# A change to a kernel

A Trainium2 kernel in raw Bass. Each change is traced through the code before it is run; then its result is given, and at the end why.

## The inputs

From the reference program:

~~~python
kernel_name = 'mk_adaln_d2_jaxref_r8_429ca6'
~~~

The reference program's inputs, by name, type and shape:

~~~text
L0_attn_x: float32 [32, 256, 128]
L0_attn_w_q: float32 [128, 128]
L0_attn_w_k: float32 [128, 128]
L0_attn_w_v: float32 [128, 128]
L0_attn_g_q: float32 [8]
L0_attn_g_k: float32 [8]
L0_attn_w_o: float32 [128, 128]
L0_attn_b_o: float32 [128]
L0_attn_gamma: float32 [128]
L0_attn_beta: float32 [128]
L0_ffn_controller: float32 [128, 32, 4]
L0_ffn_f1: float32 [128, 32, 4, 32]
L0_ffn_bias: float32 [32, 4, 32]
L0_ffn_f2: float32 [32, 4, 32, 128]
L0_c: float32 [32, 128]
L0_wmod: float32 [128, 768]
L1_attn_Wq: float32 [128, 128]
L1_attn_bq: float32 [128]
L1_attn_Wk: float32 [128, 128]
L1_attn_bk: float32 [128]
L1_attn_Wv: float32 [128, 128]
L1_attn_bv: float32 [128]
L1_attn_Wo: float32 [128, 128]
L1_attn_bo: float32 [128]
L1_ffn_w1_w: float32 [512, 128]
L1_ffn_w1_s: float32 [512]
L1_ffn_w2_w: float32 [512, 128]
L1_ffn_w2_s: float32 [512]
L1_ffn_h1_w: float32 [512, 512]
L1_ffn_h1_s: float32 [512]
L1_ffn_h2_w: float32 [512, 512]
L1_ffn_h2_s: float32 [512]
L1_ffn_w3_w: float32 [128, 512]
L1_ffn_w3_s: float32 [128]
L1_c: float32 [32, 128]
L1_wmod: float32 [128, 768]
~~~

## The kernel

This version passes the check below. Parts that the changes do not touch are left out, as marked.

~~~python
from contextlib import ExitStack
import numpy as np
import concourse.bass as bass
from concourse import mybir
# ... lines 5 to 10 stand in the diff
AX = mybir.AxisListType
P = 128
B = 32
T = 256
D = 128
TT = T // P
H = 16
HD = D // H
G = 4
MOD = 6 * D
LN_EPS = 1e-5
CHUNKS = 8
UNIT = 257
UNIT_PAD = 260
ROW_CA0, ROW_SA0, ROW_GA0, ROW_GABO0, ROW_CB0, ROW_SB0, ROW_GB0, ROW_GA1, ROW_GABO1 = range(9)
ROWS = 9
SA, CA, GA, SB, CB, GB = range(6)
NORM_FLOOR = 1e-24
SPLIT_SCALE = 64.0
COLLAPSE, SHARPNESS = 0.27, 15.0
# ... lines 31 to 36 stand in the diff
    eng.wait_ge(sem, n)
def stepped(eng, first, last, pair_first, pair_count, step):
    for b in range(first, pair_first):
        step(b, b % 2)
    with eng.Fori(0, pair_count) as i:
        step(i * 2 + pair_first, pair_first % 2)
        step(i * 2 + (pair_first + 1), (pair_first + 1) % 2)
    for b in range(pair_first + 2 * pair_count, last + 1):
        step(b, b % 2)
def setup_phase(nc, ctx, dram, sbuf, psum):
    def sem(name):
        return dram["semaphores"].enter_context(nc.semaphore(name))
# ... lines 49 to 57 left out
    rows = ctx.enter_context(nc.sbuf_tensor("rows", [B, ROWS, D], F32))
    sign = ctx.enter_context(nc.sbuf_tensor("sign", [B, 3, D], F32))
    size = ctx.enter_context(nc.sbuf_tensor("size", [B, 3, D], F32))
# ... lines 61 to 65 left out
    mod_ps = psum[0:B, 0:4 * 512].rearrange("b (l n) -> b l n", l=2)
    col_ps = psum[:, 4 * 512:4 * 512 + 5 * B].rearrange("p (j b) -> p j b", j=5)
    cols = [CA, SA, CB, SB, GB]
    with nc.Block() as block:
        @block.sync
        def _(sp):
            for layer in range(2):
                sp.dma_start(cond[:, layer, :], dram["condT"][layer]).then_inc(cond_loaded, 16)
            for layer in range(2):
                sp.dma_start(wmod[:, layer, :], dram["wmod"][layer]).then_inc(wmod_loaded, 16)
                sp.dma_start(bo_rows[:, layer, :], dram["bo"][layer].partition_broadcast(B)).then_inc(wmod_loaded, 16)
# ... lines 77 to 79 left out
            sp.dma_start(dram["table"], rows[:, :, :]).then_inc(table_stored, 16)
# ... lines 81 to 87 left out
        def _(pe):
# ... lines 89 to 94 left out
            for j, part in enumerate(cols):
# ... lines 96 to 103 left out
        def _(dve):
# ... lines 105 to 114 left out
            for row, layer, which, plus in ((ROW_CA0, 0, CA, 1.0), (ROW_SA0, 0, SA, 0.0),
                                            (ROW_CB0, 0, CB, 1.0), (ROW_SB0, 0, SB, 0.0)):
                nc.vector.tensor_scalar(rows[:, row, :], part(layer, which), plus, None, ALU.add)
# ... lines 118 to 125 left out
            for n, (layer, which) in enumerate(gates):
                nc.vector.scalar_tensor_tensor(out=size[:, n, :], in0=part(layer, which), scalar=0.25, in1=minus[:, n, :],
# ... lines 128 to 131 left out
            for n, row in enumerate((ROW_GA0, ROW_GB0, ROW_GA1)):
                nc.vector.scalar_tensor_tensor(out=rows[:, row, :], in0=sign[:, n, :], scalar=-1.0,
                                               in1=size[:, n, :], op0=ALU.add, op1=ALU.mult)
# ... lines 135 to 137 left out
            nc.vector.tensor_tensor(rows[:, ROW_GABO0, :], rows[:, ROW_GA0, :], bo_rows[:, 0, :], ALU.mult)
            nc.vector.tensor_tensor(rows[:, ROW_GABO1, :], rows[:, ROW_GA1, :], bo_rows[:, 1, :],
                                    ALU.mult).then_inc(rows_ready, 1)
def attention_0(nc, ctx, dram, sbuf, psum):
    numbers = []
    def sem(name):
        s = ctx.enter_context(nc.semaphore("a0_" + name))
        numbers.append(s.num)
        return s
    def sb(name, shape, dt=F32):
        return ctx.enter_context(nc.sbuf_tensor("a0_" + name, shape, dt))
    X, ident, ident16 = sbuf["X"], sbuf["ident"], sbuf["ident16"]
# ... lines 150 to 211 left out
    with nc.Block() as block:
        @block.sync
        def _(sp):
# ... lines 215 to 234 left out
            for dst, src in dram["experts_loads"]:
                sp.dma_start(dst, src).then_inc(dram["experts_loaded"], 16)
            stepped(sp, 0, B - 1, 4, 12, step)
        @block.tensor
        def _(pe):
# ... lines 240 to 289 left out
            def scores(b, p, c):
# ... lines 291 to 295 left out
                for kb in range(TT):
                    for r in range(2):
                        rows = slice(32 * (r0 + r), 32 * (r0 + r) + 32)
# ... lines 299 to 349 left out
        def _(act):
# ... lines 351 to 368 left out
            def gT_out(n):
                act.wait_ge(gates_psum, n + 1)
                wait(act, oT_done, n)
                nc.scalar.copy(gT[:, :], PG).then_inc(gT_done, 1)
# ... lines 373 to 390 left out
        def _(pool):
# ... lines 392 to 398 left out
            def modulate(n, p):
# ... lines 400 to 402 left out
                nc.gpsimd.tensor_tensor(scaled[:, :, :], xhat[:, :, :],
                                        mod_norm[p][:, 0:1, :].broadcast_to([P, TT, D]), ALU.mult).then_inc(scaled_done, 1)
                pool.wait_ge(scaled_done, n + 1)
                wait(pool, turned, n)
                nc.gpsimd.tensor_tensor(h[:, :, :], scaled[:, :, :],
                                        mod_norm[p][:, 1:2, :].broadcast_to([P, TT, D]), ALU.add).then_inc(h_done, 1)
# ... lines 409 to 429 left out
        def _(dve):
            def statistics(n, src, stats, stats_done, t):
                ins = nc.vector.bn_stats(stats[:, t, :], src(t))
                if t == TT - 1:
                    ins.then_inc(stats_done, 1)
# ... lines 435 to 441 left out
            def standardise(n, src, dst, mom, rstd, rstd_done, done):
# ... lines 443 to 445 left out
                last.then_inc(done, 1)
# ... lines 447 to 475 left out
            def newton_step(n, k):
                if k == 1:
                    dve.wait_ge(norm2_done, n + 1)
                    ins = nc.vector.tensor_scalar(norm2c[:, :], norm2[:, :], NORM_FLOOR, (RSQRT_LEAD * SPLIT_SCALE) ** -2, ALU.max, ALU.mult)
                else:
                    dve.wait_ge(newton, n * RSQRT_STEPS + (k - 1))
                if k == 2:
                    ins = nc.vector.tensor_scalar(seed[:, :].bitcast(I32), norm2c[:, :].bitcast(I32), -0.5, RSQRT_MAGIC,
                                                  ALU.mult, ALU.add)
                if k == 3:
                    ins = nc.vector.tensor_tensor(nw[0][:, :], seed[:, :], seed[:, :], ALU.mult)
                if k == 4:
                    ins = nc.vector.tensor_tensor(nw[1][:, :], nw[0][:, :], norm2c[:, :], ALU.mult)
                if k == 5:
                    ins = nc.vector.scalar_tensor_tensor(out=nw[2][:, :], in0=nw[1][:, :], scalar=-10.0 / 3.0, in1=nw[1][:, :],
                                                         op0=ALU.add, op1=ALU.mult)
                if k == 6:
                    ins = nc.vector.scalar_tensor_tensor(out=nw[3][:, :], in0=nw[2][:, :], scalar=5.0, in1=seed[:, :],
                                                         op0=ALU.add, op1=ALU.mult)
                if k == 7:
                    ins = nc.vector.tensor_tensor(nw[4][:, :], nw[3][:, :], nw[3][:, :], ALU.mult)
                if k == 8:
                    ins = nc.vector.scalar_tensor_tensor(out=nw[5][:, :], in0=nw[4][:, :], scalar=-0.5 * RSQRT_LEAD ** 2, in1=norm2c[:, :],
                                                         op0=ALU.mult, op1=ALU.mult)
                if k == 9:
                    wait(dve, gate_in_done, n)
                    ins = nc.vector.scalar_tensor_tensor(out=rnorm[:, :], in0=nw[5][:, :], scalar=1.5, in1=nw[3][:, :],
                                                         op0=ALU.add, op1=ALU.mult)
                ins.then_inc(newton, 1)
# ... lines 505 to 625 left out
GT = 32
NE, NS_, NF = 32, 4, 32
SLOTS = NE * NS_
CB_ = 8
NCHUNK = B // CB_
CG = CB_ * T // GT
TG = P // GT
EB = 512 // CG
ROUNDS = NE // EB
HB = 4
def experts_0(nc, ctx, dram, sbuf, psum):
    def sem(name):
        return dram["semaphores"].enter_context(nc.semaphore("e_" + name))
    def sb(name, shape, dt=F32):
        return ctx.enter_context(nc.sbuf_tensor("e_" + name, shape, dt))
    X, ident, minus_half, eps = (sbuf[k] for k in ("X", "ident", "minus_half", "eps"))
    ctrl, f1, f2, bias, tie, first_row = sbuf["experts"]
    mod_norm = [sb(f"mod_norm{i}", [P, 2, D]) for i in range(HB)]
    gates = sb("gates", [P, CB_, D])
    stats, moments = sb("stats", [P, TT, 6]), sb("moments", [P, TT, 2])
    vareps, rstd = sb("vareps", [P, TT]), sb("rstd", [P, TT])
    centred = sb("centred", [P, TT, D])
    h = [sb(f"h{i}", [P, TT, D]) for i in range(HB)]
    hT_taken = [sb(f"hT_taken{i}", [P, 2 * T]) for i in range(2)]
    best = sb("best", [P, T // GT])
    takenT = sb("takenT", [P, 2 * CB_, T])
    slots = [sb(f"slots{i}", [P, SLOTS * CG]) for i in range(2)]
    inner = [sb(f"inner{i}", [P, EB, CG]) for i in range(2)]
    relued = [sb(f"relued{i}", [P, EB, CG]) for i in range(ROUNDS)]
# ... lines 655 to 667 stand in the diff
        sem, ("turned", "turned_done", "logits_psum", "best", "takenT"))
    sent_psum, sent_done, inner_psum, inner_done, relued_done = map(
        sem, ("sent_psum", "sent", "inner_psum", "inner", "relued"))
    given_psum, given_dve, given_act = map(sem, ("given_psum", "given_dve", "given_act"))
    turned_back, givenT_dve, givenT_act, out_psum, delta_done, x_done = map(
        sem, ("turned_back", "givenT_dve", "givenT_act", "out_psum", "delta", "x_done"))
    TB_ = CB_ * TT
    LAG = CB_ + 1
    STEPS = B + LAG + 1
    QUARTERS = range(4, 8)
    def front(n):
        return 0 <= n < B
# ... lines 680 to 692 stand in the diff
        return dram["table"][n:n + 1, row:row + count, :].rearrange("o r d -> (o r d)").partition_broadcast(P)
    with nc.Block() as block:
        @block.sync
        def _(sp):
            def load(n):
                wait(sp, mod_loaded, 16 * n)
                wait(sp, h_done, n - HB + 1)
                sp.dma_start(mod_norm[n % HB][:, :, :], rows_of(n, ROW_CB0, 2)).then_inc(mod_loaded, 16)
            def load_gates(m):
                wait(sp, delta_done, m * CB_)
                for j in range(CB_):
                    sp.dma_start(gates[:, j, :], rows_of(m * CB_ + j, ROW_GB0, 1)).then_inc(gates_loaded, 16)
            for n in range(HB):
                load(n)
            load_gates(0)
            for n in range(HB, B):
                if n % CB_ == 0 and n >= 3 * CB_:
                    load_gates(n // CB_ - 2)
                load(n)
            for m in range(NCHUNK - 2, NCHUNK):
                load_gates(m)
        @block.tensor
        def _(pe):
            def turn(i):
                wait(pe, turned_done, i)
                if front(i - 1):
                    wait(pe, takenT_done, i)
                    for t in range(TT):
                        last = nc.tensor.transpose(B_TAKEN[:, t * P:(t + 1) * P], takenT[:, (i - 1) % (2 * CB_), t * P:(t + 1) * P],
                                                   ident[:, :])
                if front(i):
                    wait(pe, h_done, i + 1)
                    for t in range(TT):
                        last = nc.tensor.transpose(B_HT[:, t * P:(t + 1) * P], h[i % HB][:, t, :], ident[:, :])
                last.then_inc(turned, 1)
            def score(i):
                wait(pe, turned_done, i + 1)
# ... lines 730 to 782 stand in the diff
                wait(pe, delta_done, m * CB_ + j)
                for t in range(TT):
                    q = j * TT + t
                    wait(pe, (givenT_dve, givenT_act)[q % 2], m * (TB_ // 2) + (q // 2 + 1))
                    for g in range(TG):
                        tokens = slice(t * P + GT * g, t * P + GT * (g + 1))
                        last = nc.tensor.matmul(B_OUT[GT * g:GT * (g + 1), t * D:(t + 1) * D],
                                                takenT[:, (m * CB_ + j) % (2 * CB_), tokens], givenT[q % 4][:, g, :],
# ... lines 791 to 796 stand in the diff
                if i <= B:
                    turn(i)
                if at in QUARTERS:
                    hand_back(before, 2 * (at - 4) + 1, min(i, B))
                if s in (0, 1):
# ... lines 802 to 831 stand in the diff
                wait(act, turned, i + 1)
                wait(act, logits_psum, i - 1)
                wait(act, sent_psum, i - 2)
                part = slice(0 if front(i) else T, 2 * T if front(i - 1) else T)
                nc.scalar.copy(hT_taken[i % 2][:, part], bank[0][:, part]).then_inc(turned_done, 1)
# ... lines 837 to 846 stand in the diff
                wait(act, given_psum, (m - 1) * ROUNDS + (r + 1))
                nc.scalar.activation(relued[r][:, :, :], inner[r % 2][:, :, :], ACT.Relu).then_inc(relued_done, 1)
            for i in range(STEPS):
                m, s = back(i)
                if i <= B:
                    front_out(i)
                if s in (0, 1):
                    relu(m, 2 * s)
                    relu(m, 2 * s + 1)
                if s in (2, 3):
                    results_out(act, nc.scalar.copy, given_act, m, 2 * (s - 2), 2)
                if s in QUARTERS:
                    turned_out(act, nc.scalar.copy, givenT_act, m, 4 * (s - 4) + 1)
                if front(i - 1):
                    sent_out(i - 1)
                if s in (2, 3):
                    results_out(act, nc.scalar.copy, given_act, m, 2 * (s - 2) + 1, 2)
                if s in QUARTERS:
                    turned_out(act, nc.scalar.copy, givenT_act, m, 4 * (s - 4) + 3)
        @block.gpsimd
        def _(pool):
# ... lines 868 to 873 left out
            def residual(n):
                wait(pool, delta_done, n + 1)
# ... lines 876 to 878 left out
            for i in range(STEPS):
                m, s = back(i)
                before, at = back(i - 1)
                if at in QUARTERS:
                    residual(before * CB_ + 2 * (at - 4) + 1)
                if s in QUARTERS:
                    residual(m * CB_ + 2 * (s - 4))
                if front(i + 3):
                    root(i + 3)
        @block.vector
        def _(dve):
            def centre(n):
# ... lines 891 to 902 left out
                wait(dve, mod_loaded, 16 * (n + 1))
                wait(dve, h_done, n)
                for t in range(TT):
                    last = nc.vector.scalar_tensor_tensor(out=centred[:, t, :], in0=X[:, n * TT + t, :], scalar=moments[:, t, 0:1],
                                                          in1=mod_norm[n % HB][:, 0, :], op0=ALU.subtract, op1=ALU.mult)
                last.then_inc(centred_done, 1)
            def modulate(n):
                wait(dve, centred_done, n + 1)
                wait(dve, rstd_done, n + 1)
                wait(dve, sent_psum, n - HB + 1)
                for t in range(TT):
                    last = nc.vector.scalar_tensor_tensor(out=h[n % HB][:, t, :], in0=centred[:, t, :], scalar=rstd[:, t:t + 1],
                                                          in1=mod_norm[n % HB][:, 1, :], op0=ALU.mult, op1=ALU.add)
                last.then_inc(h_done, 1)
            def choose(n):
                def by_group(ap):
                    return ap.rearrange("p (g t) -> p g t", t=GT)
                wait(dve, takenT_done, n)
                wait(dve, logits_psum, n + 1)
                nc.vector.tensor_reduce(best[:, :], by_group(B_SCORE), AX.X, ALU.max).then_inc(best_done, 1)
                wait(dve, best_done, n + 1)
                wait(dve, out_psum, n - 2 * CB_ + 1)
                nc.vector.tensor_tensor(by_group(takenT[:, n % (2 * CB_), :]), by_group(B_SCORE),
                                        best[:, :].unsqueeze(2).broadcast_to([P, T // GT, GT]), ALU.is_equal).then_inc(takenT_done, 1)
# ... lines 927 to 933 stand in the diff
                n = m * CB_ + j
                wait(dve, out_psum, n + 1)
                wait(dve, x_done, n - 1)
# ... lines 937 to 942 stand in the diff
                centre(n + 1)
            for i in range(STEPS):
                m, s = back(i)
                before, at = back(i - 1)
                if at in QUARTERS:
                    gate(before, 2 * (at - 4) + 1)
                if s in (0, 1):
                    add_bias(m, 2 * s)
                    add_bias(m, 2 * s + 1)
                if s in (2, 3):
                    results_out(dve, nc.vector.tensor_copy, given_dve, m, 2 * (s - 2), 0)
                if s in QUARTERS:
                    turned_out(dve, nc.vector.tensor_copy, givenT_dve, m, 4 * (s - 4))
                if front(i + 2):
                    modulate(i + 2)
                if front(i):
                    choose(i)
                if s in QUARTERS:
                    turned_out(dve, nc.vector.tensor_copy, givenT_dve, m, 4 * (s - 4) + 2)
                    gate(m, 2 * (s - 4))
                if front(i + 3):
                    centre(i + 3)
                if s in (2, 3):
                    results_out(dve, nc.vector.tensor_copy, given_dve, m, 2 * (s - 2) + 1, 0)
SMALL_SCORE = 40.0
STACK_ORDER = (1, 0, 3, 2)
def attention_1(nc, ctx, dram, sbuf, psum, with_max):
    def sem(name):
        key = "sem_" + name
        if key not in sbuf["a1"]:
            sbuf["a1"][key] = dram["semaphores"].enter_context(nc.semaphore("a1_" + name))
        return sbuf["a1"][key]
    def sb(name, shape, dt=F32):
        if name not in sbuf["a1"]:
            sbuf["a1"][name] = ctx.enter_context(nc.sbuf_tensor("a1_" + name, shape, dt))
        return sbuf["a1"][name]
    X, ident, minus_half, eps, modcol = (sbuf[k] for k in ("X", "ident", "minus_half", "eps", "modcol"))
# ... lines 980 to 990 left out
    sums, recip, heads_out_tok, oT = sb("sums", [P, 2 * T]), sb("recip", [P, TT * H]), sb("heads_tok", [P, TT * H, HD]), sb("oT", [P, T])
    delta, unread = sb("delta", [P, TT, D]), sb("unread", [P, 1])
    SC = [psum[:, 1024 * i:1024 * (i + 1)] for i in range(2)]
    PO = psum[:, 2048:2560]
    PT, PQ = psum[:, 2560:3072], psum[:, 3072:3584]
    PV = PT[:, T:2 * T]
    PP = psum[:, 3584:4096]
# ... lines 998 to 1003 left out
    sums_done, sums_turned, recip_done, heads_tok_done = map(sem, ("sums", "sums_turned", "recip", "heads_tok"))
    heads_turned, oT_done, projected, delta_done, x_biased, x_done = map(
# ... lines 1006 to 1012 left out
    def gate_rows(b):
# ... lines 1014 to 1016 left out
        return src.rearrange("o r d -> (o r d)").partition_broadcast(P)
# ... lines 1018 to 1028 left out
    def table(i, lo, hi):
        return rope[:, i, :, lo:hi].unsqueeze(2).broadcast_to([P, TT, 2 * H, hi - lo])
# ... lines 1031 to 1043 left out
    def tensor(pe):
# ... lines 1045 to 1075 left out
        def maxima(b, p):
# ... lines 1077 to 1079 left out
            for c in range(CHUNKS):
                t, r0, g0 = c // G, c // 2 % 2 * 2, c % 2 * 2
                wait(pe, rowmax_done, b * CHUNKS + (c - 1))
                for g in range(2):
                    for r in range(2):
                        rows = slice(32 * (r0 + r), 32 * (r0 + r) + 32)
# ... lines 1086 to 1094 left out
        def scores(b, p, c):
# ... lines 1096 to 1103 left out
            for kb in range(TT):
                for r in range(2):
                    rows = slice(32 * (r0 + r), 32 * (r0 + r) + 32)
# ... lines 1107 to 1124 left out
        def turn_sums(n):
            pe.wait_ge(sums_done, n + 1)
            wait(pe, delta_done, n)
# ... lines 1128 to 1182 left out
    def scalar(act):
        def stacks_out(n, p, k):
# ... lines 1185 to 1187 left out
            nc.scalar.copy(dst[:, 2:4, :].rearrange("p g k -> p (g k)"), PQ).then_inc(odd_out, 1)
        def oT_out(n):
            act.wait_ge(heads_turned, n + 1)
            wait(act, projected, n)
            nc.scalar.copy(oT[:, :], PP[:, 0:T]).then_inc(oT_done, 1)
        def prob(b, c):
            act.wait_ge(scores_ready, b * CHUNKS + (c + 1))
            wait(act, heads_done, b * G + (c // 2 - 1))
            nc.scalar.activation(probs[:, c % 4, :, :, :].rearrange("p r k q -> p (r k q)"), SC[c % 2], ACT.Exp,
                                 scale=float(np.float32(1.0) / np.sqrt(np.float32(HD))) / SPLIT_SCALE ** 2).then_inc(probs_ready, 1)
# ... lines 1198 to 1211 left out
    def gpsimd(pool):
# ... lines 1213 to 1219 left out
        def rotate(n):
            pool.wait_ge(qk_done, n + 1)
            wait(pool, rope_done, n)
            half = HD // 2
            nc.gpsimd.tensor_tensor(by_sin[:, :, :, 0:half], qk[:, :, :, half:HD], table(1, 0, half), ALU.mult)
            nc.gpsimd.tensor_tensor(by_sin[:, :, :, half:HD], qk[:, :, :, 0:half], table(1, half, HD), ALU.mult).then_inc(rope_products, 1)
# ... lines 1226 to 1242 left out
    def vector(dve):
# ... lines 1244 to 1265 left out
        def add_biases(n):
# ... lines 1267 to 1269 left out
            nc.vector.tensor_tensor(qk[:, :, :, :].rearrange("p t h d -> p t (h d)"), PQ.rearrange("p (t c) -> p t c", t=TT),
                                    bqk[:, :].unsqueeze(1).broadcast_to([P, TT, 2 * D]), ALU.add).then_inc(qk_done, 1)
# ... lines 1272 to 1308 left out
        def divide(n):
# ... lines 1310 to 1315 left out
            nc.vector.tensor_tensor(heads_out_tok[:, :, :], by_head[:, :, 0:HD],
                                    recip[:, :].unsqueeze(2).broadcast_to([P, TT * H, HD]), ALU.mult).then_inc(heads_tok_done, 1)
        def residual(n, p):
# ... lines 1319 to 1321 left out
            nc.vector.tensor_tensor(delta[:, :, :], PP[:, T:2 * T].rearrange("p (t d) -> p t d", t=TT),
                                    mod_gate[p][:, 0:1, :].broadcast_to([P, TT, D]), ALU.mult).then_inc(delta_done, 1)
            dve.wait_ge(delta_done, n + 1)
            dve.wait_ge(x_biased, n + 1)
            nc.vector.tensor_tensor(tiles(n), tiles(n), delta[:, :, :], ALU.add).then_inc(x_done, 1)
        def maxima(b):
            for c in range(CHUNKS):
                t, r0, g0 = c // G, c // 2 % 2 * 2, c % 2 * 2
# ... lines 1330 to 1332 left out
                by_group = rowmax[:, t, :].rearrange("p (g r) -> p r g", r=G)
# ... lines 1334 to 1397 left out
def attention_1_bounded(nc, ctx, dram, sbuf, psum):
    def sem(name):
        key = "sem_" + name
        if key not in sbuf["a1"]:
            sbuf["a1"][key] = dram["semaphores"].enter_context(nc.semaphore("a1_" + name))
        return sbuf["a1"][key]
    def sb(name, shape, dt=F32):
        if name not in sbuf["a1"]:
            sbuf["a1"][name] = ctx.enter_context(nc.sbuf_tensor("a1_" + name, shape, dt))
        return sbuf["a1"][name]
    X, ident, ident16, minus_half, eps, modcol = (sbuf[k] for k in ("X", "ident", "ident16", "minus_half", "eps", "modcol"))
# ... lines 1409 to 1421 left out
    sums, recip, heads_out_tok, oT = sb("sums", [P, 2 * T]), sb("recip", [P, TT * H]), sb("heads_tok", [P, TT * H, HD]), sb("oT", [P, T])
# ... lines 1423 to 1435 left out
    sums_done, sums_turned, recip_done, heads_tok_done = map(sem, ("sums", "sums_turned", "recip", "heads_tok"))
# ... lines 1437 to 1469 left out
    def tensor(pe):
# ... lines 1471 to 1503 left out
        def scores(b, p, c):
# ... lines 1505 to 1509 left out
            for kb in range(TT):
                for r in range(2):
                    rows = slice(32 * (r0 + r), 32 * (r0 + r) + 32)
# ... lines 1513 to 1576 left out
    def scalar(act):
        def oT_out(n):
            act.wait_ge(heads_turned, n + 1)
            wait(act, projected, n)
            nc.scalar.copy(oT[:, :], PP[:, 0:T]).then_inc(oT_done, 1)
        def prob(b, c):
            act.wait_ge(scores_ready, b * CHUNKS + (c + 1))
            wait(act, heads_done, b * G + (c // 2 - 1))
            nc.scalar.activation(probs[:, c % 4, :, :, :].rearrange("p r k q -> p (r k q)"), SC[c % 2], ACT.Exp,
                                 scale=float(np.float32(1.0) / np.sqrt(np.float32(HD))) / SPLIT_SCALE ** 2).then_inc(probs_ready, 1)
# ... lines 1587 to 1593 left out
    def gpsimd(pool):
# ... lines 1595 to 1601 left out
        def rotate(n):
            pool.wait_ge(qk_done, n + 1)
            wait(pool, rope_done, n)
            half = HD // 2
            nc.gpsimd.tensor_tensor(by_sin[:, :, :, 0:half], qk[:, :, :, half:HD], table(1, 0, half), ALU.mult)
            nc.gpsimd.tensor_tensor(by_sin[:, :, :, half:HD], qk[:, :, :, 0:half], table(1, half, HD), ALU.mult).then_inc(rope_products, 1)
# ... lines 1608 to 1622 left out
    def vector(dve):
# ... lines 1624 to 1645 left out
        def add_biases(n):
# ... lines 1647 to 1649 left out
            nc.vector.tensor_tensor(qk[:, :, :, :].rearrange("p t h d -> p t (h d)"), PQ.rearrange("p (t c) -> p t c", t=TT),
                                    bqk[:, :].unsqueeze(1).broadcast_to([P, TT, 2 * D]), ALU.add).then_inc(qk_done, 1)
# ... lines 1652 to 1694 left out
        def divide(n):
# ... lines 1696 to 1701 left out
            nc.vector.tensor_tensor(heads_out_tok[:, :, :], by_head[:, :, 0:HD],
                                    recip[:, :].unsqueeze(2).broadcast_to([P, TT * H, HD]), ALU.mult).then_inc(heads_tok_done, 1)
# ... lines 1704 to 1737 left out
def attention_1_setup(nc, ctx, dram, sbuf, psum):
    def sem(name):
        return dram["semaphores"].enter_context(nc.semaphore("s1_" + name))
    def sb(name, shape, dt=F32):
        return ctx.enter_context(nc.sbuf_tensor("s1_" + name, shape, dt))
    modcol, ident, wqk, bqk, vpad = (sbuf[k] for k in ("modcol", "ident", "wqk1", "bqk1", "vpad1"))
# ... lines 1744 to 1746 left out
    w2, ones, b2 = sb("w2", [P, 2 * D]), sb("ones", [P, 1]), sb("b2", [1, 2 * D])
# ... lines 1748 to 1752 left out
    with nc.Block() as block:
# ... lines 1754 to 1772 left out
        def _(dve):
            def then(ins, k):
                ins.then_inc(step, 1)
# ... lines 1776 to 1804 left out
def ffn_1(nc, ctx, dram, sbuf, psum, split):
    def sem(name):
        key = "sem_" + name
        if key not in sbuf["ffn"]:
            sbuf["ffn"][key] = dram["semaphores"].enter_context(nc.semaphore("f_" + name))
        return sbuf["ffn"][key]
    def sb(name, shape, dt=F32):
        if name not in sbuf["ffn"]:
            sbuf["ffn"][name] = ctx.enter_context(nc.sbuf_tensor("ffn_" + name, shape, dt))
        return sbuf["ffn"][name]
    X, ident, minus_half, eps, modcol = (sbuf[k] for k in ("X", "ident", "minus_half", "eps", "modcol"))
# ... lines 1816 to 1824 left out
    bank = [psum[:, 512 * i:512 * (i + 1)] for i in range(8)]
# ... lines 1826 to 1831 left out
    psum_done = [sem(f"psum{i}") for i in range(4)]
    y_done, turned_back, x_done = sem("y"), sem("turned_back"), sem("x_done")
    blocks = [1, KH, KH, KH]
    sums = [KH, KH, KH, 1]
# ... lines 1836 to 1845 left out
    def make_low(eng, subtract, layer, n, k):
# ... lines 1847 to 1849 left out
        done = lo_dve if low_on_dve(layer, k) else lo_done
        subtract(lo[layer][:, k, :], full[layer][:, k, :], hi[layer][:, k, :].bitcast(F32), ALU.subtract).then_inc(done[layer], 1)
# ... lines 1852 to 1870 left out
    def tensor(pe):
# ... lines 1872 to 1877 left out
        def product(dst, layer, w0, k, first, last):
            parts = (hi, lo) if split else (full,)
            for i, part in enumerate(parts):
                ins = nc.tensor.matmul(dst, weights[:, w0:w0 + P], part[layer][:, k, :],
# ... lines 1882 to 1916 left out
        def turn_back(n):
            pe.wait_ge(y_done, n + 1)
            pe.wait_ge(full_done[0], n + 4 if not is_last(n, 3) else NT)
            for t in range(FTT):
                last = nc.tensor.transpose(bank[6][:, t * P:(t + 1) * P], y[:, t * P:(t + 1) * P], ident[:, :])
            last.then_inc(turned_back, 1)
# ... lines 1923 to 1944 left out
    def scalar(act):
        def high(n, k):
            act.wait_ge(full_done[1], n * KH + (k + 1))
            wait(act, psum_done[1], n * KH)
            nc.scalar.copy(hi[1][:, k, :], full[1][:, k, :]).then_inc(hi_done[1], 1)
# ... lines 1950 to 2016 left out
    def vector(dve):
# ... lines 2018 to 2063 left out
        def residual(n):
            dve.wait_ge(turned_back, n + 1)
            nc.vector.tensor_tensor(tiles(n), tiles(n), bank[6].rearrange("p (t d) -> p t d", t=FTT), ALU.add).then_inc(x_done, 1)
# ... lines 2067 to 2100 left out
def ffn_1_setup(nc, ctx, dram, sbuf, psum):
    def sem(name):
        return dram["semaphores"].enter_context(nc.semaphore("s2_" + name))
    def sb(name, shape, dt=F32):
        return ctx.enter_context(nc.sbuf_tensor("s2_" + name, shape, dt))
    ident, weights, weights_r, scales = (sbuf[k] for k in ("ident", "weights", "weights_r", "scales"))
    w_loaded = dram["ffn_loaded"]
# ... lines 2108 to 2111 left out
    with nc.Block() as block:
# ... lines 2113 to 2116 left out
        def _(act):
            act.wait_ge(w_loaded, 16 * len(dram["ffn_loads"]))
            nc.scalar.copy(weights_r[:, 0:H2], weights[:, 0:H2]).then_inc(rounded, 1)
            for i in range(PIECES):
                part = slice(i * WEIGHTS // PIECES, (i + 1) * WEIGHTS // PIECES)
# ... lines 2122 to 2125 left out
        def _(pe):
            pe.wait_ge(worst_done, 1)
            nc.tensor.matmul(psum[0:1, 0:P], worst[:, :], ident[:, :], start=True, stop=True).then_inc(moved, 1)
        @block.vector
        def _(dve):
            dve.wait_ge(w_loaded, 16 * len(dram["ffn_loads"]))
# ... lines 2132 to 2139 left out
            for i in range(PIECES):
                part = slice(i * WEIGHTS // PIECES, (i + 1) * WEIGHTS // PIECES)
# ... lines 2142 to 2145 left out
            nc.vector.tensor_reduce(total[:, :], psum[0:1, 0:P], AX.X, ALU.max).then_inc(scaled, 1)
            dve.wait_ge(scaled, 2)
            nc.vector.tensor_scalar(sbuf["exact_weights"][:, :], total[:, :], EXACT_BELOW, None, ALU.is_le)
def adaln_program(nc, ins, out):
    with ExitStack() as ctx:
        def sb(name, shape, dt=F32):
            return ctx.enter_context(nc.sbuf_tensor(name, shape, dt))
        psum_all = ctx.enter_context(nc.psum_tensor("psum_all", [P, 8 * 512], F32))
        psum = psum_all[:, :]
        X = sb("X", [P, B * TT, D])
        sbuf = {
            "X": X, "ident": sb("ident", [P, P]), "ident16": sb("ident16", [P, P], F16),
# ... lines 2158 to 2160 left out
        x_view = ins["x"].rearrange("b (t p) d -> p (b t) d", p=P)
        out_view = out.rearrange("b (t p) d -> p (b t) d", p=P)
        table = nc.dram_tensor("modulation_table", [B, ROWS, D], F32, kind="Internal").ap()
        dram = {
            "x": x_view, "table": table,
            "condT": [ins["c0T"], ins["c1T"]], "wmod": [ins["wmod0"], ins["wmod1"]],
            "bo": [ins["bo0"], ins["bo1"]],
# ... lines 2168 to 2170 left out
        dram["loads"] = [(sbuf["ident"][:, :], ins["ident"])]
        dram["fills"] = [(sbuf["minus_half"][:, :], -0.5), (sbuf["eps"][:, :], LN_EPS)]
        dram["fills"] += [(sbuf["biases"][:, i:i + 1], v) for i, v in enumerate((-COLLAPSE * SHARPNESS, 0.625, 0.3125))]
        dram["experts_loaded"], dram["ffn_loaded"] = ctx.enter_context(nc.semaphore("experts_loaded")), ctx.enter_context(nc.semaphore("ffn_loaded"))
        sbuf["wqk1"], sbuf["wv1"], sbuf["wo1"] = sb("wqk1", [P, 2 * D]), sb("wv1", [P, D]), sb("wo1", [P, D])
        sbuf["bqk1"], sbuf["bv1"], sbuf["rope"] = sb("bqk1", [P, 2 * D]), sb("bv1", [P, TT * D]), sb("rope", [P, 2, TT, HD])
        dram["loads"] += [
            (sbuf["wqk1"][:, :], ins["wqk1"]), (sbuf["wv1"][:, :], ins["wv1"]), (sbuf["wo1"][:, :], ins["wo1"]),
            (sbuf["bqk1"][:, :], ins["bqk1"].partition_broadcast(P)),
            (sbuf["bv1"][:, :], ins["bv1"].partition_broadcast(P)),
            (sbuf["rope"][:, :, :, :].rearrange("p i t d -> p (i t d)"), ins["rope"])]
        def either(eng, flag, name, with_flag, without_flag):
            value = eng.value_load(flag[0:1, 0:1], min_val=0, max_val=1)
            with eng.If(value == 1):
                with_flag[name](eng)
            with eng.Else():
                without_flag[name](eng)
        with ExitStack() as layer:
            def sbe(name, shape, dt=F32):
                return layer.enter_context(nc.sbuf_tensor(name, shape, dt))
            ctrl, f1, f2 = sbe("ctrl", [P, SLOTS]), sbe("f1", [P, SLOTS, NF]), sbe("f2", [P, NE, D])
            ebias, tie, first_row = sbe("ebias", [P, NE]), sbe("tie", [P, GT]), sbe("first_row", [P, P])
# ... lines 2193 to 2199 stand in the diff
                sbuf["vpad"] = [sb0(f"vpad{i}", [P, TT, H, 32]) for i in range(2)]
                sbuf["probs"] = sb0("probs", [P, 4, 2, TT, UNIT_PAD])
                sbuf["wqk0"], sbuf["wv0"], sbuf["wo0"] = sb0("wqk0", [P, 2 * D]), sb0("wv0", [P, D]), sb0("wo0", [P, D])
                sbuf["gamma"], sbuf["beta"], sbuf["gqk"] = sb0("gammacol", [P, 1]), sb0("betacol", [P, 1]), sb0("gqk", [P, 2, D])
                dram["loads"] += [
                    (sbuf["wqk0"][:, :], ins["wqk0"]), (sbuf["wv0"][:, :], ins["wv0"]), (sbuf["wo0"][:, :], ins["wo0"]),
                    (sbuf["gamma"][:, :], ins["gamma"]), (sbuf["beta"][:, :], ins["beta"]),
                    (sbuf["gqk"][:, :, :].rearrange("p a d -> p (a d)"), ins["gqk"].partition_broadcast(P)),
                    (sbuf["ident16"][:, :], ins["ident16"]),
# ... lines 2209 to 2211 left out
                with ExitStack() as first:
                    setup_phase(nc, first, dram, sbuf, psum)
                with ExitStack() as first:
                    attention_0(nc, first, dram, sbuf, psum)
            with ExitStack() as first:
                experts_0(nc, first, dram, sbuf, psum)
        with ExitStack() as layer:
            def sb2(name, shape, dt=F32):
                return layer.enter_context(nc.sbuf_tensor(name, shape, dt))
            sbuf["weights"] = sb2("weights", [P, WEIGHTS])
            sbuf["scales"], sbuf["out_scale"] = sb2("scales", [P, 4, KH]), sb2("out_scale", [P, B])
            sbuf["exact_weights"], sbuf["scales_in"], sbuf["ffn"] = sb2("exact_weights", [1, 1], I32), ins["scales"], {}
            dram["ffn_loads"] = [(sbuf["weights"][:, lo:hi], ins[k]) for k, lo, hi in (
                ("w1", W1, W2), ("w2", W2, H1), ("h1", H1, H2), ("h2", H2, W3), ("w3", W3, WEIGHTS))]
            with ExitStack() as part:
                def sb1(name, shape, dt=F32):
                    return part.enter_context(nc.sbuf_tensor(name, shape, dt))
# ... lines 2229 to 2232 left out
                sbuf["a1"], dram["sel"] = {}, ins["sel"]
                general = attention_1(nc, part, dram, sbuf, psum, True)
                bounded = attention_1_bounded(nc, part, dram, sbuf, psum)
                with ExitStack() as first:
                    attention_1_setup(nc, first, dram, sbuf, psum)
# ... lines 2238 to 2254 left out
            with ExitStack() as first:
                ffn_1_setup(nc, first, dram, sbuf, psum)
            with ExitStack() as part:
                general = ffn_1(nc, part, dram, sbuf, psum, False)
                exact = ffn_1(nc, part, dram, sbuf, psum, True)
# ... lines 2260 to 2277 left out
def kernel(**inputs):
    import concourse.bacc as bacc
    from concourse.bass_utils import run_bass_kernel_spmd
    a = {k: np.asarray(v) for k, v in inputs.items()}
    c = np.ascontiguousarray
    f32 = np.float32
    inv_freq = f32(1.0) / np.power(f32(10000.0), np.arange(0, HD, 2, dtype=f32) / f32(HD))
    angle = (np.arange(T, dtype=f32)[:, None] * inv_freq[None, :].astype(f32)).astype(f32)
    cos, sin = np.cos(angle).astype(f32), np.sin(angle).astype(f32)
    rope = np.stack([np.concatenate([cos, cos], 1), np.concatenate([-sin, sin], 1)]) * f32(SPLIT_SCALE)
    sel = np.zeros((P, H, P), f32)
# ... lines 2289 to 2298 left out
    w3_s = np.repeat(a["L1_ffn_w3_s"][:, None], KH, axis=1)
    arrays = {
        "w1": inputs_first(a["L1_ffn_w1_w"]), "w2": inputs_first(a["L1_ffn_w2_w"]), "h1": inputs_first(a["L1_ffn_h1_w"]),
        "h2": inputs_first(a["L1_ffn_h2_w"]), "w3": inputs_first(a["L1_ffn_w3_w"]),
        "scales": c(np.concatenate([by_block(a["L1_ffn_w1_s"]), by_block(a["L1_ffn_w2_s"]), by_block(a["L1_ffn_h1_s"]),
                                    by_block(a["L1_ffn_h2_s"]), w3_s], axis=1)),
        "wqk1": c(np.concatenate([a["L1_attn_Wq"], a["L1_attn_Wk"]], axis=1)), "wv1": c(by_head(a["L1_attn_Wv"], value_heads)),
        "wo1": c(a["L1_attn_Wo"].reshape(H, HD, D)[order].reshape(D, D)),
        "bqk1": c(np.concatenate([a["L1_attn_bq"], a["L1_attn_bk"]])), "bv1": c(np.tile(by_head(a["L1_attn_bv"], value_heads), TT)),
        "rope": c(rope.reshape(2, TT, P, HD).transpose(2, 0, 1, 3).reshape(P, 2 * TT * HD)),
        "sel": c(sel.reshape(P, H * P)),
        "x": c(a["L0_attn_x"]),
        "c0T": c(a["L0_c"].T), "c1T": c(a["L1_c"].T), "wmod0": c(a["L0_wmod"]), "wmod1": c(a["L1_wmod"]),
        "bo0": c(a["L0_attn_b_o"]), "bo1": c(a["L1_attn_bo"]),
        "wqk0": c(np.concatenate([a["L0_attn_w_q"], a["L0_attn_w_k"]], axis=1)),
        "wv0": c(by_head(a["L0_attn_w_v"], value_heads)),
        "wo0": c(a["L0_attn_w_o"].reshape(H, HD, D)[value_heads].reshape(D, D)),
        "gamma": c(a["L0_attn_gamma"][:, None]), "beta": c(a["L0_attn_beta"][:, None]),
        "gqk": c(np.concatenate([np.tile(a["L0_attn_g_q"], H), np.tile(a["L0_attn_g_k"], H)])),
# ... lines 2318 to 2325 stand in the diff
    ins = {k: nc.dram_tensor(f"in_{k}", v.shape, mybir.dt.from_np(v.dtype), kind="ExternalInput").ap() for k, v in arrays.items()}
    out = nc.dram_tensor("out", a["L0_attn_x"].shape, F32, kind="ExternalOutput").ap()
    adaln_program(nc, ins, out)
    return run_bass_kernel_spmd(nc, [{f"in_{k}": v for k, v in arrays.items()}], core_ids=[0]).results[0]["out"]
~~~

## The check

Each version is built for the chip and then run in the instruction-level simulator with its race detector on. The run must end, and the outputs must be finite and agree with the reference within bounds. A version can fail by a data race, a semaphore race, a deadlock, NaN or inf, wrong values, a read of memory that it has not written, or a refusal by the build. The simulator fills memory that was never written with NaN and refuses most reads of bytes that still belong to an earlier tile. The race detector takes semaphore waits and drains, with what follows from them, as order. Queue order serves between TensorE's matmuls and transposes, except in the row-tile case below; on another engine it does not order a compute instruction's write after an earlier compute instruction's read, whatever the distance. It also counts as data races, when nothing orders them, two engines on one PSUM bank and 32-partition quadrant, reads included; two matmuls from different row tiles of one tiling mode into one bank and quadrant; and two Pool instructions in which different Q7 cores both read or both write the same 16 partitions, the cores being counted from each operand's start partition. A wait on an engine's compute instruction covers its earlier compute instructions. Most reads of SBUF or PSUM bytes last written under another tensor's name are refused, padding included.

## Change 1, to the kernel above

~~~diff
--- before.py
+++ after.py
@@ -5,6 +5,7 @@
 F32 = mybir.dt.float32
 F32R = mybir.dt.float32r
 F16 = mybir.dt.float16
+BF16 = mybir.dt.bfloat16
 I32 = mybir.dt.int32
 ALU = mybir.AluOpType
 ACT = mybir.ActivationFunctionType
@@ -31,6 +32,12 @@
 RSQRT_MAGIC = float(0x5F3759DF)
 RSQRT_STEPS = 9
 RSQRT_LEAD = 0.375
+def bf16_parts(row):
+    parts = np.zeros((P, row.size), np.float32)
+    for i in range(3):
+        left = row - parts.sum(axis=0, dtype=np.float32)
+        parts[i] = (left.view(np.uint32) & np.uint32(0xFFFF0000)).view(np.float32)
+    return parts
 def wait(eng, sem, n):
     if isinstance(n, int) and n <= 0:
         return
@@ -655,13 +662,14 @@
     givenT = [sb(f"givenT{i}", [P, TG, D]) for i in range(4)]
     delta = [sb(f"delta{i}", [P, TT, D]) for i in range(2)]
     unread = sb("unread", [P, 1])
+    tie_parts, part_rows = sb("tie_parts", [P, GT], BF16), sb("part_rows", [P, P], BF16)
     sent = [s[:, :].rearrange("p (s g) -> p s g", g=CG) for s in slots]
     given = [s[:, :].rearrange("p (g s) -> p g s", s=SLOTS) for s in slots]
     bank = [psum[:, 512 * i:512 * (i + 1)] for i in range(8)]
     B_HT, B_TAKEN = bank[0][:, 0:T], bank[0][:, T:2 * T]
     B_SCORE, B_OUT = bank[1][:, 0:T], bank[1][:, T:2 * T]
-    B_TURN, B_SLOTS = bank[2:4], bank[4:8]
-    w_loaded, mod_loaded, gates_loaded = dram["experts_loaded"], sem("mod_loaded"), sem("gates_loaded")
+    B_SLOTS, RING = bank[4:6], [bank[2], bank[3], bank[6], bank[7]]
+    w_loaded, mod_loaded, gates_loaded, ties_ready = dram["experts_loaded"], sem("mod_loaded"), sem("gates_loaded"), sem("ties")
     stats_done, moments_done, vareps_done, rstd_done, centred_done, h_done = map(
         sem, ("stats", "moments", "vareps", "rstd", "centred", "h"))
     turned, turned_done, logits_psum, best_done, takenT_done = map(
@@ -680,13 +688,11 @@
     def back(i):
         u = i - LAG
         return divmod(u, CB_) if 0 <= u < B else (None, None)
-    def seconds_before_send(i):
-        u = i - LAG
-        m, s = divmod(u, CB_)
-        return ROUNDS * m + (0, 0, 1, 3, 4, 4, 4, 4)[s] if 0 <= u < B else (0 if u < 0 else ROUNDS * NCHUNK)
     def handed_before_score(i):
         u = min(max(i - LAG, 0), B)
         return CB_ * (u // CB_) + 2 * max(0, u % CB_ - 4)
+    def second_banks(m, r):
+        return [bank[0], bank[1], bank[4], bank[5]] if m == NCHUNK - 1 and r % 2 else RING
     def tiles(n):
         return X[:, n * TT:(n + 1) * TT, :]
     def rows_of(n, row, count):
@@ -730,53 +736,56 @@
                 wait(pe, takenT_done, i)
                 wait(pe, delta_done, handed_before_score(i))
                 nc.tensor.matmul(B_SCORE, ctrl[:, :], hT_taken[i % 2][:, 0:T], start=True, stop=False)
-                nc.tensor.matmul(B_SCORE, first_row[:, :], tie[:, :].unsqueeze(1).broadcast_to([P, T // GT, GT]),
+                nc.tensor.matmul(B_SCORE, part_rows[:, :], tie_parts[:, :].unsqueeze(1).broadcast_to([P, T // GT, GT]),
                                  start=False, stop=True).then_inc(logits_psum, 1)
-            def send(i):
+            def send(i, half):
                 wait(pe, turned_done, i + 1)
                 wait(pe, sent_done, i - 1)
-                wait(pe, given_dve, seconds_before_send(i))
-                wait(pe, given_act, seconds_before_send(i))
                 n = i - 1
                 for t in range(TT):
-                    for g in range(TG):
-                        rows = slice(GT * g, GT * (g + 1))
-                        last = nc.tensor.matmul(B_SLOTS[g][:, t * SLOTS:(t + 1) * SLOTS], h[n % HB][rows, t, :],
+                    for b in range(2):
+                        rows = slice(GT * (2 * half + b), GT * (2 * half + b + 1))
+                        cols = slice(half * T + t * SLOTS, half * T + (t + 1) * SLOTS)
+                        last = nc.tensor.matmul(B_SLOTS[b][:, cols], h[n % HB][rows, t, :],
                                                 hT_taken[i % 2][rows, T + t * SLOTS:T + (t + 1) * SLOTS], start=True, stop=True)
-                last.then_inc(sent_psum, 1)
+                if half == 1:
+                    last.then_inc(sent_psum, 1)
             def first_matrices(m, r):
                 wait(pe, sent_done, (m + 1) * CB_)
-                if r < 2:
-                    wait(pe, givenT_dve, m * (TB_ // 2))
-                    wait(pe, givenT_act, m * (TB_ // 2))
-                else:
-                    wait(pe, inner_done, m * ROUNDS + (r - 1))
+                wait(pe, (givenT_dve, givenT_act)[r % 2], m * (TB_ // 2))
                 for e in range(EB):
                     for s in range(NS_):
                         slot = s * NE + r * EB + e
-                        last = nc.tensor.matmul(B_TURN[r % 2][NF * s:NF * (s + 1), e * CG:(e + 1) * CG], f1[:, slot, :],
+                        last = nc.tensor.matmul(RING[r][NF * s:NF * (s + 1), e * CG:(e + 1) * CG], f1[:, slot, :],
                                                 sent[m % 2][:, slot, :], start=True, stop=True)
                 last.then_inc(inner_psum, 1)
-            def second_matrices(m, r, sends):
+            def second_matrices(m, r):
                 wait(pe, relued_done, m * ROUNDS + (r + 1))
-                wait(pe, sent_done, sends)
-                wait(pe, given_dve, m * ROUNDS + r)
-                wait(pe, given_act, m * ROUNDS + r)
+                wait(pe, inner_done, (m + 1) * ROUNDS)
+                if m == NCHUNK - 1:
+                    wait(pe, turned_done, B + 1)
+                    wait(pe, takenT_done, B)
+                    wait(pe, sent_done, B)
+                    wait(pe, delta_done, m * CB_)
+                    wait(pe, given_dve, m * ROUNDS + (r - 1))
+                    wait(pe, given_act, m * ROUNDS + (r - 1))
+                else:
+                    wait(pe, given_dve, m * ROUNDS + r)
+                    wait(pe, given_act, m * ROUNDS + r)
                 for e in range(EB):
                     for s in range(NS_):
                         rows = slice(NF * s, NF * (s + 1))
-                        last = nc.tensor.matmul(B_SLOTS[s][:, e * CG:(e + 1) * CG], f2[rows, r * EB + e, :],
+                        last = nc.tensor.matmul(second_banks(m, r)[s][:, e * CG:(e + 1) * CG], f2[rows, r * EB + e, :],
                                                 relued[r][rows, e, :], start=True, stop=True)
                 last.then_inc(given_psum, 1)
             def turn_back(m, q):
-                if q < 2:
-                    wait(pe, inner_done, (m + 1) * ROUNDS)
+                if q < 4:
                     wait(pe, given_dve, (m + 1) * ROUNDS)
                     wait(pe, given_act, (m + 1) * ROUNDS)
                 else:
-                    wait(pe, (givenT_dve, givenT_act)[q % 2], m * (TB_ // 2) + q // 2)
+                    wait(pe, (givenT_dve, givenT_act)[q % 2], m * (TB_ // 2) + (q // 2 - 1))
                 for g in range(TG):
-                    last = nc.tensor.transpose(B_TURN[q % 2][:, g * P:(g + 1) * P], given[m % 2][:, q * TG + g, :], ident[:, :])
+                    last = nc.tensor.transpose(RING[q % 4][:, g * P:(g + 1) * P], given[m % 2][:, q * TG + g, :], ident[:, :])
                 last.then_inc(turned_back, 1)
             def hand_back(m, j, choices):
                 wait(pe, takenT_done, choices)
@@ -791,6 +800,7 @@
                                                 start=True, stop=True)
                 last.then_inc(out_psum, 1)
             wait(pe, w_loaded, 16 * len(dram["experts_loads"]))
+            wait(pe, ties_ready, 1)
             for i in range(STEPS):
                 m, s = back(i)
                 before, at = back(i - 1)
@@ -802,30 +812,35 @@
                     first_matrices(m, 2 * s)
                     first_matrices(m, 2 * s + 1)
                 if s in (2, 3):
-                    second_matrices(m, 2 * (s - 2), min(i - 1, B))
+                    second_matrices(m, 2 * (s - 2))
                 if s in QUARTERS:
                     turn_back(m, 4 * (s - 4))
                     turn_back(m, 4 * (s - 4) + 1)
+                if front(i - 1):
+                    send(i, 0)
                 if front(i):
                     score(i)
+                if s in QUARTERS and not front(i):
+                    turn_back(m, 4 * (s - 4) + 2)
                 if front(i - 1):
-                    send(i)
+                    send(i, 1)
                 if s in (2, 3):
-                    second_matrices(m, 2 * (s - 2) + 1, min(i, B))
+                    second_matrices(m, 2 * (s - 2) + 1)
                 if s in QUARTERS:
-                    turn_back(m, 4 * (s - 4) + 2)
+                    if front(i):
+                        turn_back(m, 4 * (s - 4) + 2)
                     turn_back(m, 4 * (s - 4) + 3)
                     hand_back(m, 2 * (s - 4), min(i + 1, B))
         def results_out(eng, copy, done, m, r, s0):
             wait(eng, given_psum, m * ROUNDS + (r + 1))
             for s in (s0, s0 + 1):
                 slot = s * NE + r * EB
-                last = copy(given[m % 2][:, :, slot:slot + EB], B_SLOTS[s].rearrange("p (e g) -> p g e", g=CG))
+                last = copy(given[m % 2][:, :, slot:slot + EB], second_banks(m, r)[s].rearrange("p (e g) -> p g e", g=CG))
             last.then_inc(done, 1)
         def turned_out(eng, copy, done, m, q):
             wait(eng, turned_back, m * TB_ + (q + 1))
             wait(eng, out_psum, m * CB_ + (q // TT - 1))
-            copy(givenT[q % 4][:, :, :].rearrange("p g d -> p (g d)"), B_TURN[q % 2]).then_inc(done, 1)
+            copy(givenT[q % 4][:, :, :].rearrange("p g d -> p (g d)"), RING[q % 4]).then_inc(done, 1)
         @block.scalar
         def _(act):
             def front_out(i):
@@ -837,10 +852,10 @@
             def sent_out(n):
                 wait(act, sent_psum, n + 1)
                 wait(act, turned_back, (n // CB_ - 1) * TB_)
-                by_group = psum[:, 4 * 512:8 * 512].rearrange("p (g n) -> p n g", g=TG)
+                by_group = psum[:, 4 * 512:6 * 512].rearrange("p (b a t s) -> p t s a b", b=2, a=2, t=TT)
                 for t in range(TT):
                     g0 = (n % CB_ * TT + t) * TG
-                    last = nc.scalar.copy(sent[n // CB_ % 2][:, :, g0:g0 + TG], by_group[:, t * SLOTS:(t + 1) * SLOTS, :])
+                    last = nc.scalar.copy(sent[n // CB_ % 2][:, :, g0:g0 + TG].rearrange("p s (a b) -> p s a b", b=2), by_group[:, t])
                 last.then_inc(sent_done, 1)
             def relu(m, r):
                 wait(act, inner_done, m * ROUNDS + (r + 1))
@@ -927,7 +942,7 @@
             def add_bias(m, r):
                 wait(dve, inner_psum, m * ROUNDS + (r + 1))
                 wait(dve, relued_done, m * ROUNDS + (r - 1))
-                nc.vector.tensor_tensor(inner[r % 2][:, :, :], B_TURN[r % 2].rearrange("p (e g) -> p e g", g=CG),
+                nc.vector.tensor_tensor(inner[r % 2][:, :, :], RING[r].rearrange("p (e g) -> p e g", g=CG),
                                         bias[:, r * EB:(r + 1) * EB].unsqueeze(2).broadcast_to([P, EB, CG]), ALU.add).then_inc(inner_done, 1)
             def gate(m, j):
                 wait(dve, gates_loaded, 16 * CB_ * (m + 1))
@@ -937,6 +952,8 @@
                 nc.vector.tensor_tensor(delta[n % 2][:, :, :], B_OUT.rearrange("p (t d) -> p t d", t=TT),
                                         gates[:, j:j + 1, :].broadcast_to([P, TT, D]), ALU.mult).then_inc(delta_done, 1)
             wait(dve, w_loaded, 16 * len(dram["experts_loads"]))
+            nc.vector.tensor_copy(tie_parts[:, :], tie[:, :])
+            nc.vector.tensor_copy(part_rows[:, :], first_row[:, :]).then_inc(ties_ready, 1)
             centre(0)
             for n in range(2):
                 modulate(n)
@@ -2193,7 +2210,7 @@
             sbuf["experts"] = ctrl, f1, f2, ebias, tie, first_row
             dram["experts_loads"] = [
                 (ctrl[:, :], ins["ctrl"]), (f1[:, :, :].rearrange("p s f -> p (s f)"), ins["f1"]), (f2[:, :, :], ins["f2"]),
-                (ebias[:, :], ins["ebias"]), (tie[:, :], ins["tie"].partition_broadcast(P)), (first_row[:, :], ins["first_row"])]
+                (ebias[:, :], ins["ebias"]), (tie[:, :], ins["tie"]), (first_row[:, :], ins["first_row"])]
             with ExitStack() as part:
                 def sb0(name, shape, dt=F32):
                     return part.enter_context(nc.sbuf_tensor(name, shape, dt))
@@ -2318,8 +2335,8 @@
         "ctrl": c(a["L0_ffn_controller"].transpose(0, 2, 1).reshape(D, SLOTS)), "f1": c(a["L0_ffn_f1"].transpose(0, 2, 1, 3).reshape(D, SLOTS * NF)),
         "f2": c(a["L0_ffn_f2"].transpose(1, 2, 0, 3).reshape(NS_ * NF, NE, D)),
         "ebias": c(a["L0_ffn_bias"].transpose(1, 2, 0).reshape(NS_ * NF, NE)),
-        "tie": (np.arange(GT, dtype=f32) * f32(1e-6 / (GT - 1))).astype(f32),
-        "first_row": np.eye(P, 1, dtype=f32) * np.ones((1, P), f32),
+        "tie": bf16_parts((np.arange(GT, dtype=f32) * f32(1e-6 / (GT - 1))).astype(f32)),
+        "first_row": (np.arange(P)[:, None] < 3) * np.ones((P, P), f32),
         "ident": np.eye(P, dtype=f32), "ident16": np.eye(P, dtype=np.float16),
     }
     nc = bacc.Bacc("TRN2", target_bir_lowering=False, num_devices=1)
~~~

### Trace

1. The hunks in order.
- Imports: adds `BF16`.
- `bf16_parts`: host split of a row into three bf16-exact rows of a [128, 32] array.
- `experts_0` tensors: `tie_parts`, `part_rows` in bf16; `B_TURN` (banks 2,3) and `B_SLOTS` (4..7) become `B_SLOTS` = 4,5 and `RING` = 2,3,6,7; new semaphore `ties_ready`.
- `seconds_before_send` goes; `second_banks` comes: the ring, or banks 0,1,4,5 for m=3 with odd r.
- PE: the tie matmul is bf16; `send(i, half)` is split and loses its given waits; `first_matrices`, `second_matrices`, `turn_back` get new waits and banks; the order changes.
- `results_out`, `turned_out`, `sent_out`, `add_bias` follow the banks; DVE casts the ties.
- Loads: `tie` is now a [128,32] input; `first_row` has three rows of ones.

2. Constants: GT=32, CB_=8, NCHUNK=4, CG=64, TG=4, EB=8, ROUNDS=4, TB_=16, LAG=9, STEPS=42. Chunk m has s=0 at i=9+8m, and m=3 has s=0 at i=33, s=2 at 35, s=7 at 40.

3. Do the ties keep their value? Masking the low 16 bits leaves 8 significant bits per part, so three parts cover 24 bits. `parts.sum(axis=0)` adds disjoint bits exactly. `parts` has P rows and the rest are zero. `row` is `f32`, so `left` is float32 and contiguous for the view. `part_rows` is one for k<3, so the matmul adds the three parts. Ones and parts are exact in bf16. The product is accumulated in fp32; any rounding difference in the sum is at the level of the score's own ulp. The parts reach PSUM as the column sum inside one matmul, so exact or nearly so.

4. Does mixing an fp32 matmul (start) and a bf16 one (stop) in one group matter? Both write fp32 to `B_SCORE`, same quadrants and bank 1. The first clears the bits and writes, the second accumulates. But bank 1 also holds `B_OUT`, whose matmuls start=True clear bits; they sit between groups, never inside `score`. That closes.

5. Who writes the new bytes? DVE waits `w_loaded` for all six loads, casts `tie`, casts `first_row`, and increments 1. PE waits 1; a wait covers DVE's earlier instruction. Shapes: tie is [128,32] in both. Space grows by 64+256 bytes per partition, small; `tie` is unchanged at 128 bytes.

6. `send` geometry: half 0 takes groups 0,1 and half 1 takes 2,3. Group g=2a+b goes to bank 4+b, columns a*256+t*128. Row tile is g. So bank 4 is written by row tiles 0 and 2, bank 5 by row tiles 1 and 3. Before, each bank had one row tile. Different row tiles of one tiling mode into one bank and quadrant is a race unless ordered. Between half 0 and half 1 stands `score(i)` for front(i), or `turn_back`.

7. Is that separation enough? K=32 matmuls in rows 0-31 (half 0) against rows 64-95 (half 1). In `score`, full 128-row matmuls stand between; these are not of the same tiling mode and occupy every row group, and matmuls complete in program order. A full-array matmul cannot run beside a row-tiled one, so half 1 starts after half 0 drains. The arrangement `if s in QUARTERS and not front(i): turn_back(...)` shows the same idea for i≥32. Which i has front(i-1) without front(i)? Only i=32: back(32) is u=23, m=2, s=7, in QUARTERS. So turn_back(2,14) stands between: full-height transposes. Every other i from 1 to 31 has `score(i)`. So every pair is separated.

8. Is the separation recognised as order? Also half 1 at step i against half 0 at step i+1: `send(i+1,0)` waits `sent_done, i`, i.e. ACT copied n=i-1 which waited `sent_psum` i. So that is a semaphore chain. Between half 0 and half 1 no semaphore stands directly, except what the waits carry. `score(i)` before half 1 waits on ACT and DVE counts, not on half 0's completion. The check says queue order serves except between different row tiles of one tiling mode in one bank and quadrant. Whether an intervening full-row matmul counts depends on the detector; the physical argument holds since a full matmul shares row tiles with both: half 0 is ordered before the full matmul, and it before half 1. "Two matmuls from different row tiles of one tiling mode" ordered through a shared tile is plausible.

9. Half 0 and half 1 within a bank use start=True; columns disjoint; nothing accumulates. Half 1's clearing of bits leaves data. Fine.

10. `sent_out`: columns 4*512..6*512 split (b a t s), permuted to `p t s a b`; `by_group[:, t]` is p s a b. Destination g0:g0+4 split (a b), g=2a+b. Matches. The view has dims 128, 2, 2 plus partition: 4-D, legal. Dest strides 64,2,1: equal shapes.

11. Does the removed given wait in `send` matter? Banks 4,5 were read by results_out; now only m=3, odd r, when i≥35, after all sends (last i=32). Those second matrices wait `sent_done, B`. Closed.

12. `first_matrices(m,r)` writes RING[r]. Previous users of RING[r]: turned_out q=12..15 of chunk m-1. It waits only one of `givenT_dve`/`givenT_act` at m*8 by parity: q=12+r is copied by dve if even, matching r%2. ACT and DVE increments are 8 each per chunk. Good. For m=0 the banks were used by the earlier block; unchanged in kind.

13. `second_matrices(m,r)`, m<3: writes all four RING banks. DVE reads of inner: `inner_done, (m+1)*4` covers r=0..3. PE program at s=2 comes after both s=0,1; DVE's add_bias occurs at s 0,1, so progress is possible. Previous results: given waits at m*4+r. Row tiles: s writes bank RING[s] from rows 32s; first_matrices wrote RING[r] with K=128. Before that, full tiles. Bank per row tile is one. `turn_back` q<4 waits given both (m+1)*4.

14. `second_matrices` for m=3: r even RING, r odd banks 0,1,4,5. r waits given ≥12+r-1: round r-2's readers. r=1: waits given 12, so chunk 2 done. r=2 (RING) waits 13: round 0 read. r=3 waits 14: round 1 read. r=0: waits 11, but needs RING free: chunk 2's readers finished before turn_back(2,...) and inner_done 16. Fine. Bank 0: `turned_done, B+1` is ACT's 33rd copy, i=32. Bank 1: `B_SCORE` read by `takenT_done, B`; `B_OUT` read by gate: delta_done 24 covers all of chunk 2. Hand_back(2,7) is issued at i=33, before i=35. Banks 4,5: sent_done 32. Row tile conflicts: bank 1 was written by hand_back in other tilings, but delta_done orders it; bank 4 (row tile 2 now) against send's tiles, ordered by sent_done.

15. After r=3 in m=3, bank 1 is written by hand_back(3,0) at i=37: DVE/ACT must have read second_banks. turn_back(3,0) waits given 16 for both. Row tile 1 writes bank 1, then hand_back full-K matmuls after waits. Good. Engine split: results_out DVE s0=0: banks 0,1; ACT banks 4,5. Different banks.

16. Deadlock? PE at i=35: second(3,0), then second(3,1) needing given_dve 12: past. At i=36 second(3,2) needs given 13, from results r=0 at i=35 on both. second(3,3) needs 14: r=1, emitted at the end of i=35. No cycle. For m<3: second(m,1) waits given r=0; ACT order at s=2: front_out, results_out 0, sent_out(i-1), results_out 1. `sent_out(i-1)` needs send(i,1), issued before second(m,1). DVE: results 0, modulate(i+2) waits `sent_psum` i+2-3=i-1, past; choose(i) needs score. Fine.

17. turn_back q≥4 waits q//2-1: q=4 waits dve 1, i.e. q=0 copied; q=5 waits act 1. q=14 waits dve 6: counts q=0,..,10 = 6. Right bank (q-4). QUARTERS i: PE issues turn_back 4k..4k+1, send half 0, score, half 1, 4k+2, 4k+3. At i=32 turn_back(2,14) precedes half 1, waits dve 6, i.e. q=10 copied at i=31. No cycle. `sent_out(31)` on ACT precedes turned_out 15; fine. `sent_out` waits turned_back (n//8-1)*16: n=31 gives 32, past.

18. turned_out waits out_psum m*8+q//2-1: unchanged; hand_back uses q%4 buffers: q=4 needs hand_back 1 done: out_psum m*8+1. Unchanged rule. hand_back K=128, column tiles g in different quadrants.

19. Removed `turn_back` inner wait: given waits imply relued, which imply inner_done. Removed `sent_done, sends` waits in second: for m<3 those banks no longer overlap, and m=3 waits `sent_done, B`.

20. Weighing: ring and tail accesses close by named waits. Riskiest is the two halves of `send` in one bank from different row tiles, separated by `score`'s full-array matmuls, or by `turn_back(2,14)` at i=32. The special placement at i=32 covers the only gap. The forecast is a pass, with a data race there as the remaining danger.

Verdict before the run: it passes the check (chance of passing: 80 in 100).

### Result

The version failed with a data race.

~~~text
PsumBankConflict: PSUM bank conflict (core 0): PE WRITE(psum_all) and the earlier PE WRITE(psum_all) both use PSUM bank 4, partitions 0-31, and nothing orders them: the earlier instruction is PE instruction #3028 and engine PE is only synchronized with PE instructions through #3025. PSUM collision: two Tensor Engine matmuls from different row tiles (stationary operands at SBUF partitions 0 and 64, tiling mode 32x128) write the same PSUM bank quadrant (partitions 0-127 and 0-127) without ordering. The PE array runs different row tiles of one tiling mode concurrently; on trn2 this is NRT error 1004 (PSUM_COLLISION) at 4 or more fp32 columns per matmul and silently wrong sums at 1-2 columns.
Prior Instruction I-3563 :  PE Matmult out=[dt.float32@psum_all_set+2176:[[4096, 128], [1, 128]]] in=[dt.float32@e_hT_taken1_set+384:[[512, 32], [1, 128]], dt.float32@e_h0_set+128:[[256, 32], [1, 128]]] start_tensor_calc=True stop_tensor_calc=True tile_size=(32, 128) tile_position=(0, 0) 
Current Instruction I-3570 :  PE Matmult wait:S[e_turned_done]>=2 out=[dt.float32@psum_all_set+2304:[[4096, 128], [1, 128]]] in=[dt.float32@e_hT_taken1_set+33024:[[512, 32], [1, 128]], dt.float32@e_h0_set+16384:[[256, 32], [1, 128]]] start_tensor_calc=True stop_tensor_calc=True tile_size=(32, 128) tile_position=(64, 0) 
~~~

## Trying a fix

Steps 6 to 8 found this pair: out +2176 is half 0, t=1, on row tile 0; out +2304 is half 1, t=0, on row tile 64, both bank 4. The printed wait `e_turned_done>=2` covers neither. Step 7's queue-order argument fails: half 1 needs a wait on a PE instruction after half 0.

~~~diff
--- before.py
+++ after.py
@@ -824,4 +824,8 @@
                     turn_back(m, 4 * (s - 4) + 2)
                 if front(i - 1):
+                    if front(i):
+                        wait(pe, logits_psum, i + 1)
+                    else:
+                        wait(pe, turned_back, m * TB_ + 4 * (s - 4) + 3)
                     send(i, 1)
                 if s in (2, 3):
~~~

For i from 1 to 31 the wait covers `score(i)` and thus half 0; at i=32 it asks `turned_back` for 32+15=47, which `turn_back(2, 14)` supplies just before. Both increments come from PE instructions already issued, so no cycle arises, and no semaphore is added. The next half 0 is ordered through `sent_done`. Banks 4 and 5 share the cure. What remains is a fault hidden until now in the ring or in chunk 3's borrowed banks; recounting its waits found none. Chance of passing: 88 in 100.

The patched version passed the check.

The run confirms that the added waits order the two halves; the version was not run on a chip. The patch cures the fault and adds more order than needed: half 1 now also waits for `score(i)` or `turn_back(2, 14)` to finish. The try's "half 1 needs a wait on a PE instruction after half 0" is too narrow: half 0's own last matmul would serve. The i=32 branch was not tested alone.

## Why change 1 failed

The deciding rule is in the check's text: queue order serves between TensorE's matmuls and transposes, except between two matmuls from different row tiles of one tiling mode into one PSUM bank and quadrant, and matmuls issued in between are given no exemption. Before the change each group of `send` had its own bank in `B_SLOTS[g]`, so no two row tiles of it met.

The Trainium skill's PSUM page calls two row tiles writing one bank and quadrant a collision that software must prevent. The full-height matmuls of `score` stand between these two, and whether they keep the halves apart on silicon is not settled here. Harm on a chip is unclear and not run.

The trace in hindsight. Step 6 found the shared banks and the exact tile pairs. Step 7 then closed the question with "A full-array matmul cannot run beside a row-tiled one", a rule for which the trace gives no source. The TensorE page gives matmul start and completion in program order, but the PSUM page still reports collisions between row tiles.

Step 8 noticed that "Between half 0 and half 1 no semaphore stands directly", yet settled on "plausible". `if half == 1:` before `last.then_inc(sent_psum, 1)` shows that half 0 raises no semaphore of its own. The `score` between them does raise `logits_psum` after half 0, but half 1 did not wait on it; the patched version does.

Step 7 also read the placement `if s in QUARTERS and not front(i)` as evidence of safety at i=32. The `turn_back` there was no semaphore order either until something waited on `turned_back`, so that trip was likely exposed as well (not run separately). Step 20 named the right place as the riskiest, but offered the placement of matmuls as the closing line instead of a wait.

Step 18's "hand_back 1" has to be read as the first one, `hand_back(m, 0)`: it is the last reader of the buffer that q=4 reuses, and the count m*8+1 waits for it. This has no part in the fault.

To carry over. When a change packs outputs of different row tiles of one tiling mode into one PSUM bank and quadrant, look for a semaphore incremented by the earlier tile's matmul, or by a TensorE matmul or transpose after it, and awaited before the later tile's, directly or through another engine, or for a drain between the two; do not accept matmuls issued between them as that order.
